# A change to a kernel

A Trainium2 kernel in raw Bass. Each change is traced through the code before it is run; then its result is given, and at the end why.

## The inputs

The reference program's inputs, by name, type and shape:

~~~text
x: float32 [16, 256, 128]
ctx_768: float32 [16, 64, 96]
mask_1x1xSxS2_bk0: bool [1, 1, 256, 64]
g_xattn: float32 [4]
g_ffn: float32 [4]
L0_xattn_Wq: float32 [128, 512]
L0_xattn_Wk: float32 [96, 512]
L0_xattn_Wv: float32 [96, 512]
L0_xattn_Wo: float32 [512, 128]
L0_xattn_bo: float32 [128]
L0_ffn_gate_w: float32 [8, 128]
L0_ffn_down_w: float32 [8, 64, 128]
L0_ffn_down_b: float32 [8, 64]
L0_ffn_up_w: float32 [8, 128, 64]
L0_ffn_up_b: float32 [8, 128]
L1_xattn_wq: float32 [128, 128]
L1_xattn_bq: float32 [128]
L1_xattn_wk: float32 [96, 128]
L1_xattn_bk: float32 [128]
L1_xattn_wv: float32 [96, 128]
L1_xattn_bv: float32 [128]
L1_xattn_wo: float32 [128, 128]
L1_xattn_bo: float32 [128]
L1_ffn_router_w: float32 [128, 8]
L1_ffn_router_b: float32 [8]
L1_ffn_we_gate: float32 [8, 128, 128]
L1_ffn_we_up: float32 [8, 128, 128]
L1_ffn_we_down: float32 [8, 128, 128]
L2_xattn_Wq: float32 [128, 1024]
L2_xattn_Wk: float32 [96, 1024]
L2_xattn_Wv: float32 [96, 1024]
L2_xattn_Wo: float32 [1024, 128]
L2_xattn_bo: float32 [128]
L2_ffn_gate_w: float32 [8, 128]
L2_ffn_gate_bias: float32 [8]
L2_ffn_w1: float32 [8, 128, 128]
L2_ffn_w3: float32 [8, 128, 128]
L2_ffn_w2: float32 [8, 128, 128]
L2_ffn_sw1: float32 [256, 128]
L2_ffn_sw3: float32 [256, 128]
L2_ffn_sw2: float32 [128, 256]
L3_xattn_ln_gamma: float32 [128]
L3_xattn_ln_beta: float32 [128]
L3_xattn_Wq: float32 [128, 1024]
L3_xattn_Wkv: float32 [96, 2048]
L3_xattn_Wo: float32 [1024, 128]
L3_xattn_bo: float32 [128]
L3_ffn_clip_x: float32 [1]
L3_ffn_clip_down: float32 [1]
L3_ffn_w_gate: float32 [352, 128]
L3_ffn_w_up: float32 [352, 128]
L3_ffn_w_down: float32 [128, 352]
~~~

## The kernel

This version passes the check below. Parts that the changes do not touch are left out, as marked.

~~~python
from contextlib import ExitStack
import concourse.bass as bass
from concourse import mybir
F32 = mybir.dt.float32
BF16 = mybir.dt.bfloat16
F32R = mybir.dt.float32r
U8 = mybir.dt.uint8
I32 = mybir.dt.int32
ALU = mybir.AluOpType
ACT = mybir.ActivationFunctionType
AX = mybir.AxisListType
ds = bass.ds
P = 128
BATCHES = 16
SEQ = 256
D = 128
KEYS = 64
DC = 96
TILES = BATCHES * SEQ // P
BANK = 512
# ... lines 21 to 23 left out
BN = 64
OPENING_BATCH = {12: -5, 13: -4, 14: -3}
MAGIC = 12582912.0
QMAX = 127.0
NEG = -1e30
BIG = 3e38
class Layer:
    def __init__(self, l, H, dh, K, before):
# ... lines 32 to 38 stand in the diff
        self.small = dh < KEYS
        self.gfill0 = BATCHES * sum(b.halves for b in before if not b.small)
        self.prep0 = sum(b.wchunks for b in before)
        self.mn0 = sum(b.H // 8 for b in before)
        self.md0 = sum(b.H // 8 for b in before if not b.small)
ATTN = []
# ... lines 45 to 50 left out
class Signals:
    def __init__(self, sem):
        self.x_loaded = sem("x_loaded")
        self.small_loaded = sem("small_loaded")
# ... lines 55 to 57 left out
        self.attn_w_loaded = sem("attn_w_loaded")
# ... lines 59 to 61 left out
        self.f3_loaded = sem("f3_loaded")
# ... lines 63 to 69 left out
        self.wt_evac = sem("wt_evac")
        self.mn_done = sem("mn_done")
        self.m_done = sem("m_done")
        self.m_evac = sem("m_evac")
        self.n_evac = sem("n_evac")
        self.kvm_made = sem("kvm_made")
        self.kT_done = sem("kT_done")
# ... lines 77 to 81 left out
        self.bq_made = sem("bq_made")
        self.mask_made = sem("mask_made")
        self.add_row_made = sem("add_row_made")
# ... lines 85 to 115 left out
        self.f0_exp = sem("f0_exp")
        self.f0_picks_T = sem("f0_picks_T")
        self.f0_gates_T = sem("f0_gates_T")
        self.f0_idx = sem("f0_idx")
# ... lines 120 to 125 stand in the diff
        self.act0_done = sem("act0_done")
        self.down0_done = sem("down0_done")
        self.x0_done = sem("x0_done")
# ... lines 129 to 133 left out
        self.route_step = sem("route_step")
# ... lines 135 to 143 left out
        self.q_step = sem("q_step")
        self.q_done = sem("q_done")
        self.q_evac = sem("q_evac")
        self.sig_exp = sem("sig_exp")
# ... lines 148 to 190 left out
def link(eng, sm, count):
    def step_done(ins):
        count[0] += 1
        ins.then_inc(sm, 1)
        eng.wait_ge(sm, count[0])
    return step_done
def flamingo_program(nc, io):
    with ExitStack() as ctx:
        def sb(name, shape, dt=F32):
            return ctx.enter_context(nc.sbuf_tensor(name, shape, dt))
        def ps(name, shape, dt=F32):
            return ctx.enter_context(nc.psum_tensor(name, shape, dt))
        def sem(name):
            return ctx.enter_context(nc.semaphore(name))
        S = [ps("S0", [P, 1024]), ps("S1", [P, 1024])]
        PT = ps("PT", [P, 1024])
        GV = ps("GV", [P, BANK])
        OX = ps("OX", [P, BANK])
# ... lines 209 to 214 stand in the diff
        xnT = sb("xnT", [P, TILES * P])
        ctxT = sb("ctxT", [P, BATCHES * KEYS])
        arena = sb("arena", [P, 12288])
        probs = arena[:, 0:4096].rearrange("p (n c) -> p n c", n=4)
# ... lines 219 to 221 left out
        wk_in = arena[:, 11264:12288]
        ctx_in = arena[:, 8192:8192 + 8 * DC].rearrange("p (n d) -> p n d", n=8)
        wv_in = sb("wv_in", [P, 1024])
        wo_in = sb("wo_in", [P, 1024])
        hid3 = arena[:, :].rearrange("p (c t) -> p c t", c=3)
        wT = arena[:, 4096:4096 + 8 * 322].rearrange("p (c k) -> p c k", c=8)
        M = sb("M", [P, 16, D])
        N = sb("N", [P, 16, D])
        ctx_b = sb("ctx_b", [P, 2, KEYS])
        ident = sb("ident", [P, P])
        ident_bf = sb("ident_bf", [P, P], BF16)
        ones = sb("ones", [P, P])
        neg_half = sb("neg_half", [P, 1])
        eps = sb("eps", [P, 1])
        gates_in = sb("gates_in", [P, 8])
        tg = sb("tg", [P, 8])
        bo_in = sb("bo_in", [P, 4, D])
        add_row = sb("add_row", [P, D])
        ln_g = sb("ln_g", [P, 1])
        ln_b = sb("ln_b", [P, 1])
# ... lines 242 to 248 stand in the diff
        mask_in = sb("mask_in", [P, 2, KEYS], U8)
        mask_f = sb("mask_f", [P, 2, KEYS])
        mask_add = sb("mask_add", [P, 2, KEYS], BF16)
# ... lines 252 to 269 left out
        db_in = sb("db_in", [8, BN])
# ... lines 271 to 277 left out
        w0T = sb("w0T", [8, 3, BATCHES])
        w0col = sb("w0col", [P, 2, BATCHES])
        rev = sb("rev", [P, 8])
        lg = sb("lg", [P, TILES, 8])
        ra = sb("ra", [P, TILES, 8])
        rb = sb("rb", [P, TILES, 8])
        oh1 = sb("oh1", [P, TILES, 8])
        oh2 = sb("oh2", [P, TILES, 8])
        m1 = sb("m1", [P, TILES])
        m2 = sb("m2", [P, TILES])
        r1 = sb("r1", [P, TILES])
        r2 = sb("r2", [P, TILES])
# ... lines 290 to 302 left out
        q_in = sb("q_in", [P, 3, 3, P])
        q_max = sb("q_max", [P, 8])
        q_inv = sb("q_inv", [P, 8])
        wq3 = sb("wq3", [P, 3, 3, P], BF16)
        clip_in = sb("clip_in", [P, 2])
        sig = sb("sig", [P, 2])
# ... lines 309 to 315 left out
        row_d = sb("row_d", [P, P])
# ... lines 317 to 332 left out
        def _(sp):
            def load(dst, src, sm):
                sp.dma_start(dst, src).then_inc(sm, 16)
            def attention_weights(a):
                l = a.l
                if l:
                    sp.wait_ge(s.mn_done, a.mn0)
                if l == 2:
                    sp.wait_ge(s.wq1_copied, 1)
                w = a.H * a.dh
                nm = ["Wq", "Wk", "Wv", "Wo"] if l != 1 else ["wq", "wk", "wv", "wo"]
                sp.dma_start(wq_in[:, 0:w], io[f"L{l}_xattn_{nm[0]}"]).then_inc(s.attn_w_loaded, 16)
                if l == 3:
                    sp.dma_start(wk_in[0:DC, 0:w], io["L3_xattn_Wkv"][:, 0:w]).then_inc(s.attn_w_loaded, 16)
# ... lines 347 to 358 stand in the diff
            load(gates_in[:, 4:8], io["g_ffn"].partition_broadcast(P), s.gates_loaded)
            load(clip_in[:, 0:1], io["L3_ffn_clip_x"].partition_broadcast(P), s.gates_loaded)
            load(clip_in[:, 1:2], io["L3_ffn_clip_down"].partition_broadcast(P), s.gates_loaded)
            load(bo_in[:, 0, :], io["L0_xattn_bo"].partition_broadcast(P), s.gates_loaded)
            for q in range(4):
                load(x[:, 8 * q:8 * q + 8, :], x_tok[:, 8 * q:8 * q + 8, :], s.x_loaded if q else s.x0_loaded)
            for l in range(1, 4):
                load(bo_in[:, l, :], io[f"L{l}_xattn_bo"].partition_broadcast(P), s.small_loaded)
# ... lines 367 to 372 stand in the diff
            load(mask_in[:, :, :], io["mask_1x1xSxS2_bk0"].rearrange("a b (h p) k -> p (a b h) k", p=P), s.small_loaded)
            sp.wait_ge(s.consts2, 4)
            load(wd_all[:, :], io["L0_down_T"], s.f0_loaded)
# ... lines 376 to 393 left out
            for g in range(GROUPS):
                sp.wait_ge(s.y_done, g + 1)
# ... lines 396 to 402 stand in the diff
            pool.memset(ones[:, :], 1.0).then_inc(s.consts_made, 1)
            pool.memset(neg_half[:, :], -0.5).then_inc(s.consts_made, 1)
            pool.memset(eps[:, :], EPS).then_inc(s.consts_made, 1)
            pool.memset(magic[:, :], MAGIC).then_inc(s.consts_made, 1)
            pool.memset(neg_magic[:, :], -MAGIC).then_inc(s.consts_made, 1)
            pool.memset(hmask[:, :], 1.0).then_inc(s.consts_made, 1)
            pool.memset(q_in[:, :, :, :], 0.0).then_inc(s.consts_made, 1)
# ... lines 410 to 417 left out
            pool.tensor_copy(ident_bf[:, :], ident[:, :]).then_inc(s.consts2, 1)
            pool.affine_select(out=hmask[:, :], in_=hmask[:, :], compare_op=ALU.is_ge, fill=0.0, base=7,
                               pattern=[[8, 16]], channel_multiplier=-1).then_inc(s.consts2, 1)
            def attention(a):
                steps_of_layer = sum(TILES * (1 if b.l != 3 else 6) for b in ATTN[:a.l])
                per = 6 if a.l == 3 else 1
                def step(t, r, i, between=None):
                    T = a.tile0 + t
                    b = 2 * i + (r + 3) // 2
                    if r % 2 == 1 and is_batch(b):
# ... lines 428 to 433 stand in the diff
                        done(pool, s.mv_done, a.tile0 + n)
                        pool.tensor_tensor(rstd[:, j, 0:1], mv[:, j, 1:2], eps[:, :], ALU.add).then_inc(s.rstd_step, 1)
# ... lines 436 to 438 left out
                        else:
# ... lines 440 to 445 left out
                            pool.tensor_tensor(rstd[:, j, 3:4], rstd[:, j, 3:4], eps[:, :], ALU.add).then_inc(s.rstd_step, 1)
# ... lines 447 to 451 left out
                    if is_tile(n):
                        done(pool, s.mv2_done, a.tile0 + n)
                        pool.tensor_tensor(rstd2[:, q, 0:1], mv2[:, q, 1:2], eps[:, :], ALU.add).then_inc(s.rstd2_step, 1)
# ... lines 455 to 533 left out
            for g in range(2, GROUPS):
                xg = xnT[:, g * BANK:(g + 1) * BANK]
                done(pool, s.x_scaled, g)
                pool.tensor_scalar(xg, xg, MAGIC + QMAX, MAGIC - QMAX - 1.0, ALU.min, ALU.max).then_inc(s.xq_clamped, 1)
            over_partitions(1)
            def add_y(g, r):
                done(pool, s.y_mul, g)
                pool.tensor_tensor(x[:, ds(4 * g, 4), :], y[:, r, :, :], x[:, ds(4 * g, 4), :], ALU.add).then_inc(s.y_done, 1)
# ... lines 542 to 547 left out
        def _(act):
            for q in range(2):
                act.wait_ge(s.ctxT_done, q + 1)
                act.activation(ctxT[0:DC, BANK * q:BANK * q + BANK], S[0][0:DC, BANK * q:BANK * q + BANK], ACT.Copy).then_inc(s.ctxT_evac, 1)
            def gates():
                act.wait_ge(s.gates_loaded, GATES)
# ... lines 554 to 560 stand in the diff
                    act.wait_ge(s.wt_done, n + 1)
# ... lines 562 to 586 stand in the diff
                        pr = probs[:, (r + 1) % 4, 0:a.H * KEYS]
                        act.activation(pr, pr, ACT.Exp).then_inc(s.exp_done, 1)
                    n = t + 3
                    if is_tile(n):
# ... lines 591 to 595 left out
                        if a.l == 3:
                            act.activation(dst, OX[:, 0:P], ACT.Identity, scale=ln_g[:, :], bias=ln_b[:, :]).then_inc(s.xT_evac, 1)
                        else:
                            act.activation(dst, OX[:, 0:P], ACT.Copy).then_inc(s.xT_evac, 1)
                    n = t - 3
                    if is_tile(n):
                        done(act, s.xT2_done, a.tile0 + n)
                        dst = xn2T[:, (r + 1) % 2, :] if routed else xnT[:, ds(n * P, P)]
                        act.activation(dst, OX[:, P:2 * P], ACT.Copy, accum_out=token_sum[:, ds(n, 1)] if a.l == 0 else None).then_inc(s.xT2_evac, 1)
                    if routed and is_tile(t - 4):
                        done(act, s.router_done, rt0 + t - 4)
                        act.activation(lg[:, ds(t - 4, 1), :].rearrange("p a e -> p (a e)"), OX[:, 3 * P:3 * P + 8],
                                       ACT.Copy).then_inc(s.router_evac, 1)
                    def filled(k):
                        if r % 2 == 1:
# ... lines 611 to 616 left out
                            act.activation(dst.rearrange("p b (h k) -> p h b k", h=4), GV[:, :].rearrange("p (h b k) -> p h b k", h=4, b=2),
                                           ACT.Copy).then_inc(s.g_evac, 1)
# ... lines 619 to 625 left out
                        act.activation(V[:, ((r + 2) // 2) % 2, BANK * k:BANK * k + BANK], GV[:, :], ACT.Copy).then_inc(s.v_evac, 1)
# ... lines 627 to 629 left out
                    if is_tile(n):
                        for k in range(a.halves):
                            done(act, s.turned, a.half0 + a.halves * n + k)
                            done(act, s.out_done, a.tile0 + n - 2)
                            act.activation(pT[:, r % 2, BANK * k:BANK * k + BANK], PT[:, BANK * k:BANK * k + BANK],
                                           ACT.Copy).then_inc(s.turned_evac, 1)
                    if a.small and is_tile(t + 3):
                        done(act, s.q1_done, t + 3)
                        done(act, s.scores_done, a.tile0 + t + 1)
                        act.activation(qT[:, (r + 3) % 2, :], GV[:, 0:P], ACT.Identity, scale=a.scale, bias=bq_scaled[:, :]).then_inc(s.q1_evac, 1)
# ... lines 640 to 642 left out
                    if routed and is_tile(t - 3):
                        act.wait_ge(s.xT2_evac, a.tile0 + t - 2)
                        act.activation(xnT[:, ds((t - 3) * P, P)], xn2T[:, (r + 1) % 2, :], ACT.Copy).then_inc(s.xnT_copied, 1)
                return step
            prep(ATTN[0], gates)
            step = attention(ATTN[0])
            opening(step)
# ... lines 650 to 664 stand in the diff
                done(act, s.down0_done, b - 4)
                act.activation(h0[:, b % 4, :], S[b // 2 % 2][:, BANK * (b % 2):BANK * (b % 2) + SEQ], ACT.Gelu,
                               bias=w0col[:, 1, b:b + 1]).then_inc(s.act0_done, 1)
            act.wait_ge(s.bq_made, 1)
# ... lines 669 to 673 left out
            def moe(l, step):
                E, K0 = ffn_tiles[l], k0[l]
                def one(k, e):
                    done(act, s.gu_done, k)
                    done(act, s.hid_done, k - 2)
                    act.activation(silu[:, e % 2, :], S[0][:, BANK * (e % 2):BANK * (e % 2) + BANK], ACT.Silu).then_inc(s.silu_done, 1)
# ... lines 680 to 692 left out
            def second_exp():
                act.wait_ge(s.route_step, ROUTE["exp1_ready"])
                act.activation(r2[:, :], r1[:, :], ACT.Exp).then_inc(s.route_exp, 1)
# ... lines 696 to 716 left out
            def gate3(g):
                act.activation(xnT[:, ds(g * BANK, BANK)], xnT[:, ds(g * BANK, BANK)], ACT.Identity,
                               scale=sx[:, 1:2], bias=magic[:, :]).then_inc(s.x_scaled, 1)
            def integers_x(g):
# ... lines 721 to 724 left out
                act.activation(xq[:, ds(g, 1), :].rearrange("p a t -> p (a t)"), xnT[:, ds(g * BANK, BANK)], ACT.Identity,
                               bias=neg_magic[:, :]).then_inc(s.xq_made, 1)
# ... lines 727 to 748 left out
            def scale_h2(g):
                hv = hid3[:, 2, g * BANK:(g + 1) * BANK]
                act.activation(hv, hv, ACT.Identity, scale=sx[:, 3:4], bias=magic[:, :]).then_inc(s.h2_scaled, 1)
            def integers_h(g):
# ... lines 753 to 755 left out
                act.activation(hq[:, g % 2, :, :], hid3[:, :, g * BANK:(g + 1) * BANK], ACT.Identity, bias=neg_magic[:, :]).then_inc(s.hq_made, 1)
# ... lines 757 to 762 left out
        @block.vector
        def _(dve):
            dve.memset(ctxT[DC:P, :], 1.0).then_inc(s.ctx_ones, 1)
# ... lines 766 to 778 stand in the diff
                H = a.H
                W = H * KEYS
                def tokens(n):
                    return x[:, ds(n, 1), :].rearrange("p a d -> p (a d)")
                def step(t, r, i, between=None):
                    if is_tile(t - 1):
                        T, xt = a.tile0 + t - 1, tokens(t - 1)
                        dve.wait_ge(s.out_done, T + 1)
                        if a.l == 3:
                            dve.scalar_tensor_tensor(out=xt, in0=OX[:, 2 * P:3 * P], scalar=mask_row[:, (r + 1) % 2:(r + 1) % 2 + 1], in1=xt,
                                                     op0=ALU.add, op1=ALU.add).then_inc(s.x_done, 1)
                        else:
                            dve.tensor_tensor(xt, OX[:, 2 * P:3 * P], xt, ALU.add).then_inc(s.x_done, 1)
# ... lines 792 to 795 left out
                    if is_tile(t - 2):
                        T, q = a.tile0 + t - 2, (r + 2) % 4
                        done(dve, s.xT2_done, T - 2)
                        dve.wait_ge(s.rstd2_done, T + 1)
                        dve.tensor_scalar(xn2[:, r % 2, :], tokens(t - 2), mv2[:, q, 0:1],
                                          rstd2[:, q, 1:2], ALU.subtract, ALU.mult).then_inc(s.xn2_done, 1)
                    if a.l == 3 and is_tile(t - 3):
                        dve.wait_ge(s.xn2_done, a.tile0 + t - 2)
                        dve.tensor_reduce(amax_x[:, ds(t - 3, 1)], xn2[:, (r + 1) % 2, :], AX.X, ALU.max,
                                          apply_absolute_value=True).then_inc(s.amax_x_done, 1)
# ... lines 806 to 812 left out
                    if is_tile(n):
                        T, p, j = a.tile0 + n, r % 2, (r + 2) % 4
# ... lines 815 to 827 left out
                    if is_tile(n):
                        T, p, j = a.tile0 + n, (r + 1) % 2, (r + 1) % 4
# ... lines 830 to 838 left out
                    if is_tile(n):
                        T = a.tile0 + n
                        dve.wait_ge(s.rstd_done, T + 1)
# ... lines 842 to 865 left out
            prep(ATTN[0])
            step = attention(ATTN[0])
# ... lines 868 to 873 stand in the diff
            mstep(dve.tensor_scalar(mask_add[:, :, :], mask_f[:, :, :], -1.0, -NEG, ALU.add, ALU.mult))
            mstep(dve.tensor_scalar(mask_row[:, :], mask_row[:, :], -1.0, BIG, ALU.add, ALU.mult))
# ... lines 876 to 899 left out
            dve.wait_ge(s.f0_exp, 2)
# ... lines 901 to 906 left out
            route(dve.scalar_tensor_tensor(out=Z0, in0=two, scalar=W12[:, 1:2], in1=Z0, op0=ALU.mult, op1=ALU.add))
            for k in range(2):
                route(dve.tensor_scalar(ra[0:16, 2 * k:2 * k + 2, :].rearrange("p a e -> p (a e)"), ident[0:16, 0:16], W12[:, k:k + 1], None, ALU.mult))
# ... lines 910 to 920 stand in the diff
            picked = [dve.alloc_register(f"up_pick{n}") for n in range(4)]
            def up_weights(b):
                if b % 2 == 0:
                    dve.load(picked, picks0[0:1, b:b + 2, :].rearrange("p b k -> p (b k)"))
                for k in range(2):
                    rows = slice(BN * k, BN * k + BN)
# ... lines 927 to 929 left out
            def add0(b):
                done(dve, s.down0_done, b)
                xb = x[:, 2 * b:2 * b + 2, :].rearrange("p t d -> p (t d)")
                dve.tensor_tensor(xb, PT[:, BANK * (b % 2):BANK * (b % 2) + SEQ], xb, ALU.add).then_inc(s.x0_done, 1)
# ... lines 934 to 952 stand in the diff
                    if b + 3 < BATCHES:
                        up_weights(b + 3)
# ... lines 955 to 959 left out
                    batch()
            dve.wait_ge(s.x0_done, BATCHES)
# ... lines 962 to 967 stand in the diff
                    done(dve, s.silu_done, k)
                    done(dve, s.down_done, k - 2)
                    dve.tensor_tensor(hid[:, e % 2, :], S[1][:, BANK * (e % 2):BANK * (e % 2) + BANK], silu[:, e % 2, :],
                                      ALU.mult).then_inc(s.hid_done, 1)
                def gather(k, g, e):
                    done(dve, s.down_done, k)
                    done(dve, s.acc_done, k - 1)
                    for q in range(4):
                        xt = x[:, ds(4 * g + q, 1), :].rearrange("p a d -> p (a d)")
                        ins = dve.scalar_tensor_tensor(
                            out=xt, in0=PT[:, BANK * (e % 2) + P * q:BANK * (e % 2) + P * q + P],
                            scalar=gate[:, ds(4 * g + q, 1), e:e + 1].rearrange("p a b -> p (a b)"), in1=xt,
                            op0=ALU.mult, op1=ALU.add)
                    ins.then_inc(s.acc_done, 1)
                product(K0, 0)
# ... lines 983 to 988 stand in the diff
                        gather(E * g + (K0 + e), g, e)
                g = GROUPS - 1
# ... lines 991 to 1084 left out
            def clamp_h(g):
                hv = hq[:, g % 2, :, :]
                done(dve, s.hq_made, g)
                dve.tensor_scalar(hv, hv, QMAX, -QMAX - 1.0, ALU.min, ALU.max).then_inc(s.h_clamped, 1)
            def scale_y(g):
# ... lines 1090 to 1092 left out
                dve.tensor_tensor(y[:, r, :, :], PT[:, BANK * r:BANK * r + BANK].rearrange("p (t d) -> p t d", d=D),
                                  row_scale[:, :].unsqueeze(1).to_broadcast([P, 4, D]), ALU.mult).then_inc(s.y_mul, 1)
# ... lines 1095 to 1103 left out
        def _(pe):
            def mm(out, lhsT, rhs, start=True, stop=True):
                return pe.matmul(out, lhsT, rhs, start=start, stop=stop)
            def keep_busy(count, bank):
                for _ in range(count):
                    mm(bank[:, 0:P], ones[:, :], ones[:, :])
# ... lines 1110 to 1112 left out
            pe.wait_ge(s.ctx_loaded, 16)
            for n in range(8):
                ins = pe.transpose(S[0][0:DC, P * n:P * n + P], ctx_in[:, n, :], ident[:, :])
# ... lines 1116 to 1122 stand in the diff
                    pe.wait_ge(s.ctxT_evac, 2)
                for c in range(a.wchunks):
                    if c >= 4:
                        pe.wait_ge(s.wt_evac, a.prep0 + c - 3)
                    if c == 2 and a.l == 3:
                        pe.wait_ge(s.w2_evac, 8)
                        pe.wait_ge(s.w2_low, 5)
                    o = wT_bank(c)
                    pe.transpose(o[:, 0:P], wq_in[:, c * P:c * P + P], ident[:, :])
# ... lines 1132 to 1162 stand in the diff
                def step(t, r, i, between=None):
                    n = t + 2
                    if is_tile(n):
                        T, p = a.tile0 + n, r % 2
                        gb = 2 * i + (r + 2) // 2
                        pe.wait_ge(s.xT_evac, T + 1)
# ... lines 1169 to 1172 left out
                        else:
                            pair = i + (r + 2) // 4
                            pe.wait_ge(s.g_evac, a.gfill0 + 2 * a.halves * pair + 2 * a.halves)
                            gs = ds(2 * (pair % 2) + ((r + 2) // 2) % 2, 1)
                        for k in range(a.halves):
                            o = S[p][:, BANK * k:BANK * k + BANK]
                            cols = slice(BANK * k, BANK * k + BANK)
# ... lines 1180 to 1253 left out
                    def output():
                        vb = 2 * i + r // 2
                        pe.wait_ge(s.v_evac, a.fill0 + a.halves * vb + a.halves)
# ... lines 1257 to 1262 left out
                        for c in range(a.C):
                            if c % 4 == 0:
                                done(pe, s.turned_evac, a.half0 + a.halves * t + c // 4)
                            ins = mm(OX[:, 2 * P:3 * P], pT[:, r % 2, P * c:P * c + P], V[:, (r // 2) % 2, P * c:P * c + P],
                                     start=(c == 0), stop=(c == a.C - 1))
# ... lines 1268 to 1274 stand in the diff
                        turn(1)
                    if a.small and is_tile(t + 3):
                        pe.wait_ge(s.xT_evac, a.tile0 + t + 4)
# ... lines 1278 to 1281 left out
                        mm(GV[:, 0:P], wq1, xT[:, (r + 3) % 2, :]).then_inc(s.q1_done, 1)
# ... lines 1283 to 1292 left out
            pe.wait_ge(s.add_row_made, 2)
            step = attention(ATTN[0])
            opening(step)
            steps(pe, step)
            pe.wait_ge(s.mask_made, 5)
# ... lines 1298 to 1322 stand in the diff
                done(pe, s.act0_done, b - 4)
                mm(S[b // 2 % 2][:, BANK * (b % 2):BANK * (b % 2) + SEQ], wd_sel[:, b, :], xnT[:, SEQ * b:SEQ * b + SEQ]).then_inc(s.up0_done, 1)
# ... lines 1325 to 1347 left out
            pe.wait_ge(s.x0_done, BATCHES)
            def moe(l, step, down_w):
                E, K0 = ffn_tiles[l], k0[l]
                def gate_up(k, g, e):
# ... lines 1352 to 1355 left out
                    for n, sm in enumerate((s.silu_done, s.hid_done)):
                        done(pe, sm, k - 2)
                        cols = slice(P * (E * n + e), P * (E * n + e) + P)
# ... lines 1359 to 1423 left out
            mm(GV[:, 0:D], ones[:, :], row_d[:, :]).then_inc(s.q3_rs, 1)
            pe.wait_ge(s.q_evac, 4)
            def gate_up3(g):
                done(pe, s.xq_made, g)
                rhs = xq[:, ds(g, 1), :].rearrange("p a t -> p (a t)")
                for c in range(3):
# ... lines 1430 to 1432 left out
                    mm(S[1][:, BANK * c:BANK * c + BANK] if c < 2 else PT[:, BANK:2 * BANK], wq3[:, 1, c, :], rhs).then_inc(s.gu3_done, 1)
# ... lines 1434 to 1446 left out
            down3(0, 0)
            down3(1, 1)
            with pe.Fori(1, 4) as i:
# ... lines 1450 to 1464 stand in the diff
        "L2_ffn_gate_bias", "L2_ffn_w1", "L2_ffn_w3", "L2_ffn_w2", "L2_ffn_sw1", "L2_ffn_sw3",
        "L2_ffn_sw2",
        "L3_xattn_ln_gamma", "L3_xattn_ln_beta", "L3_xattn_Wq", "L3_xattn_Wkv", "L3_xattn_Wo", "L3_xattn_bo",
        "L3_ffn_clip_x", "L3_ffn_clip_down", "L3_ffn_w_gate", "L3_ffn_w_up", "L3_ffn_w_down"]
def kernel(**inputs):
    import numpy as np
    import concourse.bacc as bacc
    from concourse.bass_utils import run_bass_kernel_spmd
    nc = bacc.Bacc("TRN2", target_bir_lowering=False, num_devices=1)
# ... lines 1474 to 1479 stand in the diff
    for name in _INS:
        laid_out[name] = inputs[name]
# ... lines 1482 to 1484 left out
        io[name] = nc.dram_tensor(f"in_{name}", a.shape, mybir.dt.from_np(a.dtype), kind="ExternalInput").ap()
# ... lines 1486 to 1489 left out
~~~

## The check

Each version is built for the chip and then run in the instruction-level simulator with its race detector on. The run must end, and the outputs must be finite and agree with the reference within bounds. A version can fail by a data race, a semaphore race, a deadlock, NaN or inf, wrong values, a read of memory that it has not written, or a refusal by the build. The simulator fills memory that was never written with NaN and refuses most reads of bytes that still belong to an earlier tile.

## Change 1, to the kernel above

~~~diff
--- before.py
+++ after.py
@@ -32,7 +32,7 @@
         self.l, self.H, self.dh, self.K, self.scale = l, H, dh, K, dh ** -0.5
         self.C = H // 2
         self.halves = H * KEYS // BANK
-        self.wchunks = H * dh // P
+        self.wchunks = H * dh // P if dh == KEYS else 0
         self.tile0 = TILES * l
         self.half0 = TILES * sum(b.halves for b in before)
         self.fill0 = BATCHES * sum(b.halves for b in before)
@@ -120,6 +120,7 @@
         self.f0_T_evac = sem("f0_T_evac")
         self.f0_cols = sem("f0_cols")
         self.f0_cols_evac = sem("f0_cols_evac")
+        self.table_warm = sem("table_warm")
         self.wd_made = sem("wd_made")
         self.wu_made = sem("wu_made")
         self.up0_done = sem("up0_done")
@@ -209,6 +210,7 @@
         halves = lambda t: (t[:, 0:BANK], t[:, BANK:2 * BANK])
         m_banks = [halves(PT), halves(S[0])]
         n_banks = [(GV[:, :], OX[:, :]), halves(S[1])]
+        n1_banks = [halves(S[1]), (GV[:, :], S[0][:, 0:BANK])]
         def wT_bank(c):
             return halves(S[1 - c // 2 % 2])[c % 2]
         x = sb("x", [P, TILES, D])
@@ -242,7 +244,10 @@
         bq_in = sb("bq_in", [P, 1])
         hmask = sb("hmask", [P, 16])
         bq_scaled = sb("bq_scaled", [P, 1])
-        kvm = arena[:, 0:16 * (DC + 1)].rearrange("p (h k) -> p h k", h=16)
+        wvT1 = sb("wvT1", [P, DC + 1])
+        table = sb("table", [P, 1])
+        kvm_a = arena[:, 10368:10368 + 8 * (DC + 1)].rearrange("p (h k) -> p h k", h=8)
+        kvm_b = arena[:, 11392:11392 + 8 * (DC + 1)].rearrange("p (h k) -> p h k", h=8)
         kT = M[:, 0:8, :].rearrange("p h d -> p (h d)")
         wq1 = M[:, 8, :]
         qT = sb("qT", [P, 2, P])
@@ -347,12 +352,12 @@
                     sp.dma_start(wv_in[0:DC, 0:w], io["L3_xattn_Wkv"][:, w:2 * w]).then_inc(s.attn_w_loaded, 16)
                 else:
                     sp.dma_start(wk_in[0:DC, 0:w], io[f"L{l}_xattn_{nm[1]}"]).then_inc(s.attn_w_loaded, 16)
-                    sp.dma_start(wv_in[0:DC, 0:w], io[f"L{l}_xattn_{nm[2]}"]).then_inc(s.attn_w_loaded, 16)
+                    if l != 1:
+                        sp.dma_start(wv_in[0:DC, 0:w], io[f"L{l}_xattn_{nm[2]}"]).then_inc(s.attn_w_loaded, 16)
                 sp.dma_start(wo_in[:, 0:w].rearrange("p (c n) -> p c n", n=D),
                              io[f"L{l}_xattn_{nm[3]}"].rearrange("(c p) n -> p c n", p=P)).then_inc(s.attn_w_loaded, 16)
                 if l == 1:
                     sp.dma_start(wk_in[DC:DC + 1, 0:P], io["L1_xattn_bk"].rearrange("(a n) -> a n", a=1)).then_inc(s.attn_w_loaded, 16)
-                    sp.dma_start(wv_in[DC:DC + 1, 0:P], io["L1_xattn_bv"].rearrange("(a n) -> a n", a=1)).then_inc(s.attn_w_loaded, 16)
             sp.dma_start(ctx_in[:, :, :], io["ctx_768"].rearrange("b k d -> (b k) d").rearrange("(n p) d -> p n d", p=P)).then_inc(s.ctx_loaded, 16)
             attention_weights(ATTN[0])
             load(gates_in[:, 0:4], io["g_xattn"].partition_broadcast(P), s.gates_loaded)
@@ -367,6 +372,7 @@
             load(ln_g[:, :], io["L3_xattn_ln_gamma"].rearrange("(p a) -> p a", a=1), s.small_loaded)
             load(ln_b[:, :], io["L3_xattn_ln_beta"].rearrange("(p a) -> p a", a=1), s.small_loaded)
             load(bq_in[:, :], io["L1_xattn_bq"].rearrange("(p a) -> p a", a=1), s.small_loaded)
+            load(wvT1[:, :], io["L1_v_T"], s.small_loaded)
             load(router_b[:, :], io["L1_ffn_router_b"].partition_broadcast(P), s.small_loaded)
             load(gbias[:, :], io["L2_ffn_gate_bias"].partition_broadcast(P), s.small_loaded)
             load(gwT[:, :, :].rearrange("p a e -> p (a e)"), io["gates_T"], s.small_loaded)
@@ -396,7 +402,7 @@
                 sp.dma_start(out_tok[:, 4 * g:4 * g + 4, :], x[:, 4 * g:4 * g + 4, :]).then_inc(stored[g % 2], 16)
             for n in range(2):
                 sp.wait_ge(stored[n], 16 * (GROUPS // 2))
-        W_LOADS = [64, 160, 224, 288]
+        W_LOADS = [64, 128, 192, 256]
         @block.gpsimd
         def _(pool):
             pool.memset(ident[:, :], 0.0).then_inc(s.consts_made, 1)
@@ -428,6 +434,11 @@
                         par = ((r + 3) // 2) % 2
                         done(pool, s.v_done, a.fill0 + a.halves * (b - 2) + a.halves - 1)
                         pool.tensor_copy(ctx_b[0:DC + 1, par, :], ctxT[0:DC + 1, ds(b * KEYS, KEYS)]).then_inc(s.ctx_b_done, 1)
+                    if a.l == 0 and isinstance(t, int) and t in (25, 27):
+                        pool.wait_ge(s.small_loaded, SMALL)
+                        half, heads = (kvm_a, slice(0, 8)) if t == 25 else (kvm_b, slice(8, 16))
+                        pool.tensor_tensor(half[:, :, :], wvT1[:, :].unsqueeze(1).to_broadcast([P, 8, DC + 1]),
+                                           hmask[:, heads].unsqueeze(2).to_broadcast([P, 8, DC + 1]), ALU.mult).then_inc(s.kvm_made, 1)
                     n = t + 4
                     if is_tile(n):
                         j = r
@@ -554,7 +565,7 @@
                 act.activation(tg[:, :], gates_in[:, :], ACT.Tanh).then_inc(s.tg_made, 1)
                 act.activation(sig[:, :], clip_in[:, :], ACT.Exp, scale=-1.0).then_inc(s.sig_exp, 1)
                 act.wait_ge(s.tg_made, 1)
-            def prep(a, between=None, columns=None):
+            def prep(a, between=None):
                 K = a.K
                 for c in range(a.wchunks):
                     n = a.prep0 + c
@@ -562,25 +573,33 @@
                     act.activation(wT[:, c, 0:P + 2 * K], wT_bank(c)[:, 0:P + 2 * K], ACT.Copy).then_inc(s.wt_evac, 1)
                 if between:
                     between()
-                if a.small:
-                    for q in range(2):
-                        act.wait_ge(s.kT_done, q + 1)
-                        act.activation(kT[:, BANK * q:BANK * q + BANK], S[0][:, BANK * q:BANK * q + BANK], ACT.Copy).then_inc(s.m_evac, 1)
-                if columns:
-                    columns()
                 for q in range(a.H // 8):
                     for out, banks, sm, func, scale in ((M, m_banks[q], s.m_evac, ACT.Copy, a.scale),
                                                         (N, n_banks[q], s.n_evac, ACT.Identity, tg[0:K, a.l:a.l + 1])):
-                        if out is M and a.small:
-                            continue
                         act.wait_ge(s.m_done if out is M else s.mn_done, (a.md0 if out is M else a.mn0) + q + 1)
                         by_parity = out[0:K, 8 * q:8 * q + 8, :].rearrange("p (c e) d -> p e c d", e=2)
                         for e in range(2):
                             ins = act.activation(by_parity[:, e, :, :], banks[e][0:K, :].rearrange("p (c d) -> p c d", d=D), func, scale=scale)
                         ins.then_inc(sm, 1)
+            def keys1(q):
+                act.wait_ge(s.kT_done, q + 1)
+                act.activation(kT[:, BANK * q:BANK * q + BANK], S[0][:, BANK * q:BANK * q + BANK], ACT.Copy).then_inc(s.m_evac, 1)
+            def values1(q):
+                a1 = ATTN[1]
+                act.wait_ge(s.mn_done, a1.mn0 + q + 1)
+                by_parity = N[0:a1.K, 8 * q:8 * q + 8, :].rearrange("p (c e) d -> p e c d", e=2)
+                for e in range(2):
+                    ins = act.activation(by_parity[:, e, :, :], n1_banks[q][e][0:a1.K, :].rearrange("p (c d) -> p c d", d=D),
+                                         ACT.Identity, scale=tg[0:a1.K, 1:2])
+                ins.then_inc(s.n_evac, 1)
             def attention(a):
                 routed, rt0 = a.l in (1, 2), TILES * (a.l - 1)
                 def step(t, r, i, between=None):
+                    if a.l == 0 and isinstance(t, int):
+                        if t in (32, 33):
+                            keys1(t - 32)
+                        if t in (34, 35):
+                            values1(t - 34)
                     n = t + 1
                     if is_tile(n):
                         done(act, s.sub_done, a.tile0 + n)
@@ -650,15 +669,13 @@
             steps(act, step)
             act.wait_ge(s.route_step, ROUTE["exp0_ready"])
             act.activation(lg[0:16, 1, :], lg[0:16, 0, :], ACT.Exp, accum_out=r1[0:16, 0:1]).then_inc(s.f0_exp, 1)
-            def second_exp0():
-                act.wait_ge(s.route_step, ROUTE["second0_ready"])
-                act.activation(r2[0:16, 0:1], m2[0:16, 0:1], ACT.Exp).then_inc(s.f0_exp, 1)
-            def columns0():
-                act.wait_ge(s.f0_gates_T, 1)
-                act.activation(w0T[:, :, :].rearrange("p a b -> p (a b)"), PT[0:8, 0:3 * BATCHES], ACT.Copy).then_inc(s.f0_T_evac, 1)
-                act.wait_ge(s.f0_cols, 1)
-                act.activation(w0col[:, :, :].rearrange("p a b -> p (a b)"), PT[:, BANK:BANK + 2 * BATCHES], ACT.Copy).then_inc(s.f0_cols_evac, 1)
-            prep(ATTN[1], second_exp0, columns0)
+            act.wait_ge(s.route_step, ROUTE["second0_ready"])
+            act.activation(r2[0:16, 0:1], m2[0:16, 0:1], ACT.Exp).then_inc(s.f0_exp, 1)
+            act.wait_ge(s.f0_gates_T, 1)
+            act.activation(w0T[:, :, :].rearrange("p a b -> p (a b)"), PT[0:8, 0:3 * BATCHES], ACT.Copy).then_inc(s.f0_T_evac, 1)
+            act.wait_ge(s.f0_cols, 1)
+            act.activation(w0col[:, :, :].rearrange("p a b -> p (a b)"), PT[:, BANK:BANK + 2 * BATCHES], ACT.Copy).then_inc(s.f0_cols_evac, 1)
+            act.activation(table[:, :], eps[:, :], ACT.Gelu).then_inc(s.table_warm, 1)
             step1 = attention(ATTN[1])
             def gelu(b):
                 done(act, s.up0_done, b)
@@ -766,13 +783,13 @@
             def prep(a):
                 if a.l:
                     dve.wait_ge(s.add_row_made, 2 * a.l)
-                dve.tensor_scalar(add_row[:, :], bo_in[:, a.l, :], tg[:, a.l:a.l + 1], 1.0 / a.H, ALU.mult, ALU.mult).then_inc(s.add_row_made, 1)
+                dve.tensor_scalar(add_row[:, :], bo_in[:, a.l, :], tg[:, a.l:a.l + 1], 1.0 if a.small else 1.0 / a.H, ALU.mult, ALU.mult).then_inc(s.add_row_made, 1)
                 dve.wait_ge(s.add_row_made, 2 * a.l + 1)
                 row = N[DC:DC + 1, 0:a.H, :]
                 bias = add_row[DC:DC + 1, :].unsqueeze(1).to_broadcast([1, a.H, D])
                 if a.small:
                     dve.wait_ge(s.n_evac, a.mn0 + a.H // 8)
-                    dve.tensor_tensor(row, row, bias, ALU.add).then_inc(s.add_row_made, 1)
+                    dve.tensor_tensor(row[:, 0, :], row[:, 0, :], add_row[DC:DC + 1, :], ALU.add).then_inc(s.add_row_made, 1)
                 else:
                     dve.tensor_copy(row, bias).then_inc(s.add_row_made, 1)
             def attention(a):
@@ -868,6 +885,7 @@
             dve.wait_ge(s.x0_loaded, 16)
             opening(step)
             dve.wait_ge(s.small_loaded, SMALL)
+            dve.tensor_scalar(bq_scaled[:, :], bq_in[:, :], ATTN[1].scale, None, ALU.mult).then_inc(s.bq_made, 1)
             mstep = link(dve, s.mask_made, [0])
             mstep(dve.tensor_copy(mask_f[:, :, :], mask_in[:, :, :]))
             mstep(dve.tensor_reduce(mask_row[:, :], mask_f[:, :, :], AX.X, ALU.max))
@@ -910,11 +928,6 @@
             at("gates0")
             dve.wait_ge(s.f0_picks_T, 1)
             dve.tensor_scalar(picks0[:, :, :].rearrange("p b k -> p k b"), GV[0:1, 0:32].rearrange("p (k b) -> p k b", k=2), -1.0, 8.0, ALU.mult, ALU.add).then_inc(s.f0_idx, 1)
-            a1 = ATTN[1]
-            dve.tensor_scalar(bq_scaled[:, :], bq_in[:, :], a1.scale, None, ALU.mult).then_inc(s.bq_made, 1)
-            dve.wait_ge(s.wt_evac, a1.prep0 + 1)
-            dve.tensor_tensor(kvm[:, :, :], wT[:, 0, P + a1.K:P + 2 * a1.K].unsqueeze(1).to_broadcast([P, 16, a1.K]),
-                              hmask[:, :].unsqueeze(2).to_broadcast([P, 16, a1.K]), ALU.mult).then_inc(s.kvm_made, 1)
             dve.wait_ge(s.f0_loaded, F0)
             dve.wait_ge(s.f0_idx, 1)
             dve.wait_ge(s.f0_cols_evac, 1)
@@ -934,19 +947,6 @@
             for b in range(3):
                 up_weights(b)
             prep(ATTN[1])
-            dve.wait_ge(s.f3_loaded, 80)
-            dve.wait_ge(s.sig_exp, 1)
-            q = link(dve, s.q_step, [0])
-            q(dve.tensor_reduce(q_max[:, 0:6], q_in[:, 0:2, :, :].rearrange("p a c d -> p (a c) d"), AX.X, ALU.max, apply_absolute_value=True))
-            q(dve.tensor_reduce(q_max[:, 6:7], q_in[:, 2, :, :].rearrange("p c d -> p (c d)"), AX.X, ALU.max, apply_absolute_value=True))
-            for n in (2, 5):
-                q(dve.memset(q_max[96:P, n:n + 1], 1.0))
-            q(dve.tensor_scalar(q_max[:, 0:7], q_max[:, 0:7], 1.0 / QMAX, None, ALU.mult))
-            q(dve.reciprocal(q_inv[:, 0:7], q_max[:, 0:7]))
-            q(dve.tensor_scalar(row_d[:, :], ident[:, :], q_max[:, 6:7], tg[:, 7:8], ALU.mult, ALU.mult))
-            q(dve.tensor_scalar(sig[:, :], sig[:, :], 1.0, None, ALU.add))
-            q(dve.reciprocal(sig[:, :], sig[:, :]))
-            q(dve.tensor_scalar(sig[:, :], sig[:, :], 1.0 / QMAX, None, ALU.mult))
             step1 = attention(ATTN[1])
             for b in range(BATCHES):
                 def batch():
@@ -962,6 +962,25 @@
             steps(dve, step1)
             def bct(v):
                 return v.unsqueeze(2).to_broadcast([P, TILES, 8])
+            q = link(dve, s.q_step, [0])
+            def weight_scales(e):
+                if e == 0:
+                    dve.wait_ge(s.f3_loaded, 80)
+                    dve.wait_ge(s.sig_exp, 1)
+                    q(dve.tensor_reduce(q_max[:, 0:6], q_in[:, 0:2, :, :].rearrange("p a c d -> p (a c) d"), AX.X, ALU.max, apply_absolute_value=True))
+                if e == 2:
+                    q(dve.tensor_reduce(q_max[:, 6:7], q_in[:, 2, :, :].rearrange("p c d -> p (c d)"), AX.X, ALU.max, apply_absolute_value=True))
+                if e == 4:
+                    for n in (2, 5):
+                        q(dve.memset(q_max[96:P, n:n + 1], 1.0))
+                    q(dve.tensor_scalar(q_max[:, 0:7], q_max[:, 0:7], 1.0 / QMAX, None, ALU.mult))
+                if e == 5:
+                    q(dve.reciprocal(q_inv[:, 0:7], q_max[:, 0:7]))
+                    q(dve.tensor_scalar(row_d[:, :], ident[:, :], q_max[:, 6:7], tg[:, 7:8], ALU.mult, ALU.mult))
+                if e == 6:
+                    q(dve.tensor_scalar(sig[:, :], sig[:, :], 1.0, None, ALU.add))
+                    q(dve.reciprocal(sig[:, :], sig[:, :]))
+                    q(dve.tensor_scalar(sig[:, :], sig[:, :], 1.0 / QMAX, None, ALU.mult))
             def moe(l, step):
                 E, K0 = ffn_tiles[l], k0[l]
                 def product(k, e):
@@ -983,6 +1002,8 @@
                 for e in range(E):
                     product(K0 + e + 1, (e + 1) % E)
                     gather(K0 + e, 0, e)
+                    if l == 1:
+                        weight_scales(e)
                 with dve.Fori(1, GROUPS - 1) as g:
                     for e in range(E):
                         product(E * g + (K0 + e + 1), (e + 1) % E)
@@ -1116,7 +1137,7 @@
                 if n % 4 == 3:
                     ins.then_inc(s.ctxT_done, 1)
             keep_busy(WARM_WEIGHTS, OX)
-            def prep(a, between=None):
+            def prep(a):
                 K = a.K
                 pe.wait_ge(s.attn_w_loaded, W_LOADS[a.l])
                 if a.l == 0:
@@ -1132,31 +1153,36 @@
                     pe.transpose(o[:, P:P + K], wk_in[0:K, c * P:c * P + P], ident[0:K, 0:K])
                     pe.transpose(o[:, P + K:P + 2 * K], wv_in[0:K, c * P:c * P + P], ident[0:K, 0:K]).then_inc(s.wt_done, 1)
                 pe.wait_ge(s.wt_evac, a.prep0 + min(a.wchunks, 4))
-                if a.small:
-                    for q in range(2):
-                        mm(S[0][:, BANK * q:BANK * q + BANK], wk_in[0:K, 0:P], ctxT[0:K, BANK * q:BANK * q + BANK]).then_inc(s.kT_done, 1)
-                    between()
-                    pe.wait_ge(s.kvm_made, 1)
                 for q in range(a.H // 8):
                     heads = [(h, slice(P * (h // 2 % 4), P * (h // 2 % 4) + P), slice(64 * (h % 2), 64 * (h % 2) + 64))
                              for h in range(8 * q, 8 * q + 8)]
                     if q == 1:
                         pe.wait_ge(s.wt_evac, a.prep0 + a.wchunks)
-                    if not a.small:
-                        for h, cols, rows in heads:
-                            ins = mm(m_banks[q][h % 2][0:K, cols], wT[rows, h // 2, P:P + K], wT[rows, h // 2, 0:P])
-                        ins.then_inc(s.m_done, 1)
                     for h, cols, rows in heads:
-                        if a.small:
-                            ins = mm(n_banks[q][h % 2][0:K, cols], kvm[:, h, :], wo_in[:, 0:P])
-                        else:
-                            c = h // 2
-                            ins = mm(n_banks[q][h % 2][0:K, cols], wT[rows, c, P + K:P + 2 * K], wo_in[rows, c * P:c * P + P])
+                        ins = mm(m_banks[q][h % 2][0:K, cols], wT[rows, h // 2, P:P + K], wT[rows, h // 2, 0:P])
+                    ins.then_inc(s.m_done, 1)
+                    for h, cols, rows in heads:
+                        c = h // 2
+                        ins = mm(n_banks[q][h % 2][0:K, cols], wT[rows, c, P + K:P + 2 * K], wo_in[rows, c * P:c * P + P])
                     ins.then_inc(s.mn_done, 1)
                 if a.l == 0:
                     keep_busy(WARM_MN, S[0])
                 pe.wait_ge(s.m_evac, a.mn0 + a.H // 8)
                 pe.wait_ge(s.n_evac, a.mn0 + a.H // 8)
+            def keys1():
+                K = DC + 1
+                pe.wait_ge(s.attn_w_loaded, W_LOADS[1])
+                for q in range(2):
+                    mm(S[0][:, BANK * q:BANK * q + BANK], wk_in[0:K, 0:P], ctxT[0:K, BANK * q:BANK * q + BANK]).then_inc(s.kT_done, 1)
+            def values1(q):
+                K = DC + 1
+                pe.wait_ge(s.kvm_made, q + 1)
+                if q == 1:
+                    pe.wait_ge(s.m_evac, ATTN[1].mn0 + 1)
+                for h in range(8):
+                    cols = slice(P * (h // 2), P * (h // 2) + P)
+                    ins = mm(n1_banks[q][h % 2][0:K, cols], (kvm_a, kvm_b)[q][:, h, :], wo_in[:, 0:P])
+                ins.then_inc(s.mn_done, 1)
             def attention(a):
                 H, K = a.H, a.K
                 routed, rt0 = a.l in (1, 2), TILES * (a.l - 1)
@@ -1268,7 +1294,12 @@
                         ins.then_inc(s.out_done, 1)
                     if isinstance(t, int) and t in DRAIN:
                         pe.wait_ge(s.sub_done, a.tile0 + TILES - 1)
-                        keep_busy(WARM_DRAIN, S[0])
+                        if a.l == 0 and t == 31:
+                            keys1()
+                        elif a.l == 0 and t in (33, 34):
+                            values1(t - 33)
+                        else:
+                            keep_busy(WARM_DRAIN, S[0][:, 0:P] if a.l else S[1][:, 0:P])
                     if is_tile(t):
                         turn(0)
                     if is_tile(t) and a.halves == 2:
@@ -1298,25 +1329,28 @@
             pe.wait_ge(s.xT2_evac, TILES)
             pe.wait_ge(s.f0_loaded, F0)
             pe.wait_ge(s.small_loaded, SMALL)
+            pe.wait_ge(s.n_evac, ATTN[2].mn0)
+            keep_busy(WARM_POOLED, S[1])
             pe.wait_ge(s.route_step, ROUTE["pooled"])
             mm(OX[0:16, 0:8], pooled[:, :], gwT[:, 0, :]).then_inc(s.f0_logits, 1)
-            def gates0():
-                pe.wait_ge(s.route_step, ROUTE["picked0"])
-                for k in range(2):
-                    ins = pe.transpose(GV[0:1, 16 * k:16 * k + 16], lg[0:16, 3, 2 + k:3 + k], ident[0:16, 0:16])
-                ins.then_inc(s.f0_picks_T, 1)
-                pe.wait_ge(s.route_step, ROUTE["gates0"])
-                for n, v in enumerate((oh1[0:16, 0, :], oh2[0:16, 0, :], lg[0:16, 2, :])):
-                    ins = pe.transpose(PT[0:8, 16 * n:16 * n + 16], v, ident[0:16, 0:16])
-                ins.then_inc(s.f0_gates_T, 1)
-                pe.wait_ge(s.f0_T_evac, 1)
-                for k in range(2):
-                    rows = slice(BN * k, BN * k + BN)
-                    mm(PT[rows, BANK:BANK + 16], ones[0:16, 0:BN], ra[0:16, 2 * k:2 * k + 2, :].rearrange("p a e -> p (a e)"))
-                    ins = mm(PT[rows, BANK + 16:BANK + 32], db_in[:, :], w0T[:, k, :])
-                ins.then_inc(s.f0_cols, 1)
-                pe.wait_ge(s.f0_idx, 1)
-            prep(ATTN[1], gates0)
+            keep_busy(WARM_PICKS, S[1])
+            pe.wait_ge(s.route_step, ROUTE["picked0"])
+            for k in range(2):
+                ins = pe.transpose(GV[0:1, 16 * k:16 * k + 16], lg[0:16, 3, 2 + k:3 + k], ident[0:16, 0:16])
+            ins.then_inc(s.f0_picks_T, 1)
+            pe.wait_ge(s.route_step, ROUTE["gates0"])
+            for n, v in enumerate((oh1[0:16, 0, :], oh2[0:16, 0, :], lg[0:16, 2, :])):
+                ins = pe.transpose(PT[0:8, 16 * n:16 * n + 16], v, ident[0:16, 0:16])
+            ins.then_inc(s.f0_gates_T, 1)
+            pe.wait_ge(s.f0_T_evac, 1)
+            for k in range(2):
+                rows = slice(BN * k, BN * k + BN)
+                mm(PT[rows, BANK:BANK + 16], ones[0:16, 0:BN], ra[0:16, 2 * k:2 * k + 2, :].rearrange("p a e -> p (a e)"))
+                ins = mm(PT[rows, BANK + 16:BANK + 32], db_in[:, :], w0T[:, k, :])
+            ins.then_inc(s.f0_cols, 1)
+            pe.wait_ge(s.f0_idx, 1)
+            pe.wait_ge(s.m_evac, ATTN[2].mn0)
+            keep_busy(WARM_COLUMNS, S[1])
             pe.wait_ge(s.f0_cols_evac, 1)
             def up0(b):
                 pe.wait_ge(s.wd_made, b + 1)
@@ -1450,15 +1484,16 @@
                 for r in range(2):
                     down3(2 * i + r, r)
 GATES = 5 * 16
-SMALL = 10 * 16
+SMALL = 11 * 16
 F0 = 5 * 16
 WARM_UP, WARM_WEIGHTS, WARM_MN, WARM_DRAIN = 8, 2, 6, 2
+WARM_POOLED, WARM_PICKS, WARM_COLUMNS = 4, 14, 6
 ROUTE = {"pooled": 1, "exp0_ready": 3, "second0_ready": 8, "picked0": 10, "gates0": 20, "exp1_ready": 33, "exp2_ready": 42}
 Q3 = {"inverses": 6, "weights": 10, "x_scale": 3, "h_scale": 3 + GROUPS + 2}
 _INS = ["x", "ctx_768", "mask_1x1xSxS2_bk0", "g_xattn", "g_ffn",
         "L0_xattn_Wq", "L0_xattn_Wk", "L0_xattn_Wv", "L0_xattn_Wo", "L0_xattn_bo",
         "L0_ffn_down_b", "L0_ffn_up_b",
-        "L1_xattn_wq", "L1_xattn_bq", "L1_xattn_wk", "L1_xattn_bk", "L1_xattn_wv", "L1_xattn_bv",
+        "L1_xattn_wq", "L1_xattn_bq", "L1_xattn_wk", "L1_xattn_bk",
         "L1_xattn_wo", "L1_xattn_bo",
         "L1_ffn_router_w", "L1_ffn_router_b", "L1_ffn_we_gate", "L1_ffn_we_up", "L1_ffn_we_down",
         "L2_xattn_Wq", "L2_xattn_Wk", "L2_xattn_Wv", "L2_xattn_Wo", "L2_xattn_bo",
@@ -1474,6 +1509,7 @@
     arrays, io = {}, {}
     laid_out = {
         "gates_T": np.concatenate([np.asarray(inputs["L0_ffn_gate_w"]).T, np.asarray(inputs["L2_ffn_gate_w"]).T], axis=1),
+        "L1_v_T": np.concatenate([np.asarray(inputs["L1_xattn_wv"]), np.asarray(inputs["L1_xattn_bv"])[None, :]], axis=0).T,
         "L0_down_T": np.asarray(inputs["L0_ffn_down_w"]).transpose(2, 0, 1).reshape(D, EXPERTS * BN),
         "L0_up_T": np.asarray(inputs["L0_ffn_up_w"]).transpose(2, 0, 1).reshape(BN, EXPERTS * D),
     }
~~~

### Trace

1. Hunks in order.
 - `wchunks` becomes 0 for the small layer. `table_warm`, `n1_banks`, `wvT1` and `table` are added, and `kvm` is split into `kvm_a`/`kvm_b` in `arena`.
 - SP: the L1 `wv` and `bv` loads go, `L1_v_T` is loaded under `small_loaded`, and `W_LOADS` is 64/128/192/256.
 - Pool: L0 steps 25 and 27 build `kvm_a`, `kvm_b`.
 - ACT: `keys1` at L0 steps 32, 33 and `values1` at 34, 35. The f0 columns become inline, with a Gelu warm-up.
 - DVE: bias on head 0 only, `bq_scaled` earlier, and the `q_step` chain spread over the L1 `moe`.
 - PE: `keys1` at 31, `values1` at 33, 34. Drain fill goes to `S[1]` in L0, with new fills around the f0 router.
 - Host: `SMALL` 11, `L1_v_T`, and `_INS` without `wv`, `bv`.

2. Load counts. L0 issues wq, wk, wv, wo = 64. L1 now issues wq, wk, wo, bk = 64, total 128. L2 reaches 192 and L3 256, so `W_LOADS` agrees. L1's loads wait for `mn_done` at `a.mn0`, and L2's for `ATTN[2].mn0`, so no later group can fill an earlier wait. For `small_loaded`: three bo, ln_g, ln_b, bq, wvT1, router_b, gbias, gwT, mask = 11, hence 176.

3. Arena bytes. `kvm_a` is columns 10368 to 11143 and `kvm_b` is 11392 to 12167. `wk_in` is 11264 to 12287, an overlap with `kvm_b` in name. Does the L1 wk load hit it? L1 has 16 heads of dh 8, so w = 128 and it writes 11264 to 11391; `kvm_b` starts at 11392. L0's wk was consumed by the prep transposes before `mn_done`, and Pool at step 25 or 27 has waited for `v_done` of late batches, issued later by PE. L2 refills `wk_in` only after `mn_done >= ATTN[2].mn0`, after both `values1` groups. `wq_in` is on a left-out line; if it were 10240 on, its 128 columns would end at 10368.

4. Layout of `wvT1`. concat gives [97,128] and `.T` gives [128,97], what the old transpose of `wv_in` with its bias row made. `hmask[:, heads]` selects 0:8 then 8:16. Both `tensor_tensor` inputs are SBUF, legal for GpSimd. `hmask` is Pool's own early product. `small_loaded` orders the DMA.

5. Keys. PE at 31: `mm(S[0][:, BANK*q...], wk_in[0:K,0:P], ctxT[0:K,...])`. S[0] held tile 30 (step 28, r=0); `sub_done >= 31` covers tile 30. ACT at 32 waits `kT_done >= 1`, at 33 `>= 2`, and writes `kT` in `M`. The last L0 reads of `M` are G fills that PE issued before `keys1`, and MATMULs complete in order (the Trainium skill, "TensorE: Matmul & The Clock Gate"). That closes the WAR hazard.

6. Values. PE at 33 writes both S[1] banks. Tile 31 sat in S[1] (step 29, r=1); step 31 ran turn on tile 31's probabilities, which come after its subtraction, so S[1] is free. At 34, q=1 writes GV and S[0] bank 0: `m_evac >= mn0+1` says `keys1(0)` has been evacuated. `keys1(1)` is in S[0] bank 1, untouched. GV's last use was the last V fill, whose `v_evac` PE waited for in `output`. Even heads go to banks[0], odd to banks[1], columns 128*(h//2) with h local, matching ACT's `(c e)` split. ACT overwrites N after `mn_done`, behind every L0 V fill on PE.

7. Could the two queues cycle? PE 31 waits for `sub_done` (DVE); ACT 32 waits PE 31; ACT 33 needs only `kT_done` 2; PE 34 waits ACT 32; ACT 34 waits PE 33; ACT 35 waits PE 34. Each waits on an earlier step of the other, so there is no cycle. This needs steps 25 and 27 to be Python integers, step 35 to exist in L0, and DRAIN to hold 31, 33, 34; `steps` and DRAIN are left out. ACT's `is_tile(t - 4)` shows the body written for step 35.

8. Drain fill in S[1] for L0. Is a fill possible before tile 31 is subtracted? At 32 the turn of tile 31 is behind, so S[1] is free, and `values1(0)` comes at 33. If DRAIN held 30, the fill would need more than `sub_done >= 31` against tile 31's scores; if it held 35, the fill would meet ACT's read of `values1(0)`. The members are on an unprinted line, so this stays a risk and not a finding.

9. Router on PE. `wait_ge(n_evac, ATTN[2].mn0)` precedes the fill in S[1] and the GV transposes. PT and OX are outside the new value banks. `m_evac >= ATTN[2].mn0` comes before `up0`, so both key banks are out before S[0] is rewritten. ACT inline order: `f0_exp` 1, 2, then gates, then columns; PE gives `f0_gates_T` then `f0_cols` after `f0_T_evac`. DVE waits for `f0_exp` 2 before gates. This is the former order minus prep.

10. Counters. `m_evac` gets 2 for L1 from `keys1`, `n_evac` 2 from `values1`, `mn_done` 2 from PE. `m_done` is not touched, as `md0` skips small layers. `prep0` for L2 no longer counts a chunk and `wt_done`/`wt_evac` lose one each, on both sides. The removed DVE wait `wt_evac >= prep0+1` went with its only reader.

11. Bias. N row 96 of head 0 gets the full `bo*tg`; before, each of 16 heads got 1/16. Every head's probabilities sum to 1 over the keys and `ctxT` row 96 is 1, so the sum is equal. DVE waits `n_evac` first. Both operands are one row at partition 96.

12. `q_step`. e=0 gives 1; e=2 gives 2; e=4 gives 3, 4, 5; e=5 gives 6, 7; e=6 gives 8, 9, 10. `Q3["inverses"]` 6 and `"weights"` 10 still match, and each link waits on its own count. It needs at least 7 expert tiles in L1; the router has 8 columns. Could a consumer stand ahead of L1's moe on Pool or ACT? Those waits are on left-out lines. `bq_scaled` now follows `small_loaded`, and ACT waits `bq_made`.

13. Warm-up. `table` reads `eps`, made in the opening constants and used since; the Gelu result has no reader. SBUF grows by about 392 bytes per partition; the total cannot be formed.

14. Weighing. No printed line fails. The riskiest new access is `values1` writing S[1] at step 33, closed by the turn of tile 31 at step 31. The residual risk is the contents of DRAIN, the static step range and unseen `q_step` consumers. The forecast is a pass.

Verdict before the run: it passes the check (chance of passing: 70 in 100).

### Result

The version passed the check.

## Why change 1 passed

A near version failed with a data race:

~~~text
PsumBankConflict: PSUM bank conflict (core 0): PE WRITE(GV) and the earlier Activation READ(GV) both use PSUM bank 6, partitions 0-31, and nothing orders them: the earlier instruction is Activation instruction #177 and engine PE is only synchronized with Activation instructions through #176.
Prior Instruction I-2160 : ACT Activation wait:S[mn_done]>=3 out=[dt.float32@N_set+1024:[[2048, 97], [256, 4], [1, 128]]] in=[dt.float32@GV_set:[[512, 97], [1, 512]], 0, dt.float32@tg_set+1:[[8, 97], [1, 1]], 0] func=ActivationFunctionType.Identity 
[cut]
~~~

From that version to this one:

~~~diff
--- before.py
+++ after.py
@@ -1330,5 +1330,5 @@
             pe.wait_ge(s.f0_loaded, F0)
             pe.wait_ge(s.small_loaded, SMALL)
-            pe.wait_ge(s.n_evac, ATTN[1].mn0 + 1)
+            pe.wait_ge(s.n_evac, ATTN[2].mn0)
             keep_busy(WARM_POOLED, S[1])
             pe.wait_ge(s.route_step, ROUTE["pooled"])
@@ -1351,5 +1351,4 @@
             pe.wait_ge(s.f0_idx, 1)
             pe.wait_ge(s.m_evac, ATTN[2].mn0)
-            pe.wait_ge(s.n_evac, ATTN[2].mn0)
             keep_busy(WARM_COLUMNS, S[1])
             pe.wait_ge(s.f0_cols_evac, 1)
~~~

The weak point is PSUM bank reuse after the early value products. `values1(1)` on PE fills GV and the first bank of `S[0]`. ACT empties them later, and PE then writes GV again in the L0 router transposes.

The near run's prior instruction waits for `mn_done` >= 3, writes `N_set+1024` and reads GV. That is `values1(1)`, e = 0. So `ATTN[1].mn0` is 1 and `ATTN[2].mn0` is 3.

The near version waited for `n_evac` >= `ATTN[1].mn0 + 1` = 2, which proves only `values1(0)`. Its wait for 3 stood behind the column matmuls. The PE write of GV is likely `pe.transpose(GV[0:1, 16 * k:16 * k + 16], ...)`, issued before that wait; the message does not print it.

This version waits for 3 before the first router matmul. The third increment sits on the e = 1 ACTIVATE. The Trainium skill, "PSUM — Partial Sum Buffer", gives ScalarE a strict FIFO queue, so the e = 0 read of GV is behind it. The same wait puts the `S[1]` fill after `values1(0)`.

The rule, that two engines' accesses to one bank and quadrant must be ordered, comes from the message and that page. Chip behaviour: not run.

The trace in hindsight. The forecast was right. Step 9 decides it: it names `wait_ge(n_evac, ATTN[2].mn0)` ahead of "the GV transposes", the line the near version lacked there. It does not work out the value 3 or say that the increment sits on the second ACTIVATE, and step 14 ranks the `S[1]` write at step 33 as riskier. 

Steps 3, 7, 8 and 12 rested in part on left-out lines: the place of `wq_in`, the members of DRAIN, the static step range, the expert tile count and the `q_step` consumers. The pass settles these for the simulator only.

To carry over. When products are moved earlier into PSUM banks that a later phase writes again, compute for each bank the evacuation count of the last group that used it, and check that a wait covering that count stands before the first new write to that bank.
